# A change to a kernel

A Trainium2 kernel in raw Bass. Each change is traced through the code before it is run; then its result is given, and at the end why.

## The inputs

From the reference program:

~~~python
kernel_name = 'mk_flamingo_gated_d1_seqx_r8_b3ad37'
~~~

The reference program's inputs, by name, type and shape:

~~~text
x: float32 [4, 256, 256]
ctx_1024: float32 [4, 256, 128]
g_xattn: float32 [1]
g_ffn: float32 [1]
L0_xattn_in_proj_w: float32 [256, 128]
L0_xattn_conv_w: float32 [256, 4]
L0_xattn_conv_b: float32 [256]
L0_xattn_x_proj_w: float32 [40, 256]
L0_xattn_dt_proj_w: float32 [256, 8]
L0_xattn_dt_proj_b: float32 [256]
L0_xattn_A_log: float32 [256, 16]
L0_xattn_D: float32 [256]
L0_ffn_gate_w: float32 [8, 256]
L0_ffn_shared_wg: float32 [352, 256]
L0_ffn_shared_wu: float32 [352, 256]
L0_ffn_shared_wd: float32 [256, 352]
L0_ffn_exp_wg: float32 [8, 176, 256]
L0_ffn_exp_wu: float32 [8, 176, 256]
L0_ffn_exp_wd: float32 [8, 256, 176]
~~~

## The kernel

This version passes the check below.

~~~python
from contextlib import ExitStack
import numpy as np
import concourse.bass as bass
from concourse import mybir
F32 = mybir.dt.float32
BF16 = mybir.dt.bfloat16
U32 = mybir.dt.uint32
ALU = mybir.AluOpType
ACT = mybir.ActivationFunctionType
P = 128
B, L, D = 4, 256, 256
DM, DI, DS, DC, DR = 128, 256, 16, 4, 8
EH = DI // P
LH = L // P
KT = D // P
NE, FF = 8, 176
NU = NE + 2
FCAT = NU * FF
FB = (FCAT + P - 1) // P
LASTF = FCAT - (FB - 1) * P
SCALE = 2.5
EPS = 1e-5
PC_CONVW = 0
PC_CONVB = PC_CONVW + EH * DC
PC_DTB = PC_CONVB + EH
PC_D = PC_DTB + EH
PC_ALOG = PC_D + EH
PC_GX = PC_ALOG + EH * DS
PC_GF = PC_GX + 1
PC_IOTA = PC_GF + 1
NPC = PC_IOTA + NE
XROWS = 3 * 2 * DS
XM = XROWS + DR
DA_RING, DBU_RING, PROD_RING, HT_RING = 2, 3, 3, 3
STEPS = B * DS
SPLIT = (0, B - 1)
PARTS = [(b, lo, lo + n) for b in range(B) for n in ([1] if b in SPLIT else [LH]) for lo in range(0, LH, n)]
W = EH * L
UNITS = B * LH * NU
FIRST_UNIT = 5
UNITS_PER_STEP = (1.0, 1.3, 1.3, 1.3, 1.0)
GROUPS = [(0, 4), (4, 8), (8, 12), (12, FB)]
NG = len(GROUPS)
def group_last_unit(g):
    return (min(GROUPS[g][1] * P, FCAT) - 1) // FF
def part_end(p):
    b, lo, hi = PARTS[p]
    return b * DS + hi * DS // LH
def part_of(m):
    return next(p for p in range(len(PARTS)) if m < part_end(p))
def step_range(m):
    b, n = divmod(m, DS)
    if b not in SPLIT:
        return b, n, 1, 0, L
    half, k = divmod(n, DS // LH)
    return b, LH * k, LH, half * P, (half + 1) * P
def expert_schedule():
    at, room, step = {}, 0.0, 0
    for unit in range(UNITS):
        t = unit // NU
        first = next(part_end(p) for p, (b, lo, hi) in enumerate(PARTS) if t < b * LH + hi) + FIRST_UNIT
        if unit % NU >= 2:
            first += 2
        while step < first or room < 1.0:
            step += 1
            room = min(room, 0.99) + UNITS_PER_STEP[min(step // DS, B)]
        room -= 1.0
        at.setdefault(step, []).append(unit)
    return at
def schedule():
    before = {3: ([], ["project"], ["project_out"], []), 4: ([], [], [], ["tap0"]), 5: ([], [], [], ["tap1"]),
              6: ([], [], [], ["tap2"]), 7: ([], [], ["tanh_u"], ["silu_u"]), 8: ([], ["xproj"], ["xproj_out"], []),
              9: (["split0"], ["dt"], ["dt_out", "split1"], []),
              10: (["split2"], [], ["softplus"], ["split3"]), 11: ([], [], ["skip", "log_1"], ["log_2"]),
              12: (["delta"], [], [], [])}
    behind = {1: ([], [], [], ["gate_y"]), 2: ([], ["to_tokens"], ["residual"], ["stats"]),
              3: (["variance"], [], [], ["norm"]),
              4: ([], ["to_features"], ["to_features_out"], []), 5: ([], ["logits"], ["logits_out"], []),
              6: (["route0", "route1"], [], ["route2", "route3"], ["route4"]), 7: (["route5", "route6"], [], [], [])}
    order = [("load", 0)]
    for n in sorted(before):
        order += [(t, 0) for part in before[n] for t in part]
    order += [("first", 0), ("spread_b", 0), ("spread_b", 1), ("spread_b", 2)]
    unit_at = expert_schedule()
    for s in range(max(max(unit_at), STEPS + max(behind)) + 1):
        b, n = divmod(s, DS)
        units = unit_at.get(s, [])
        front, fill, read, follow = [], [], [], []
        for table, of, k in [(behind, p, s - part_end(p)) for p in range(len(PARTS))] + [(before, b + 1, n)]:
            if k in table and (table is behind or of < B):
                for a, part in zip((front, fill, read, follow), table[k]):
                    a += [(t, of) for t in part]
        if b < B:
            z = {0: "z_stats", 4: "z_norm", 6: "z_gate"} if b in SPLIT else {0: "z_stats", 12: "z_norm", 14: "z_gate"}
            if n in z:
                follow.append((z[n], b))
        if units:
            order.append(("up", units[0]))
        if s < STEPS:
            order.append(("spread_c", s))
        if 0 <= s + 3 < DS // 2:
            order.append(("spread_b", s + 3))
        if units and units[0]:
            order.append(("gate", units[0] - 1))
        if units:
            order.append(("hidden", units[0]))
        order += fill + front
        if s < STEPS:
            order.append(("scan", s))
        if units and units[0]:
            order.append(("mul", units[0] - 1))
        if 1 <= s <= STEPS:
            order.append(("prod", s - 1))
        order += read + follow
        for u in units[1:]:
            order += [("up", u), ("gate", u - 1), ("mul", u - 1), ("hidden", u)]
    order += [("gate", UNITS - 1), ("mul", UNITS - 1)]
    return order + [("flush", UNITS)]
def mixer(nc, ctxT, x, params, w_in, w_x, w_dt, w_gate, w_up, w_down, ident_in, sel_in, out):
    order = schedule()
    with ExitStack() as stack:
        def sb(name, shape, dt=F32):
            return stack.enter_context(nc.sbuf_tensor(name, shape, dt))
        def ps(name, shape, dt=F32):
            return stack.enter_context(nc.psum_tensor(name, shape, dt))
        def sem(name):
            return stack.enter_context(nc.semaphore(name))
        ctx_sb = sb("ctx_sb", [P, B, L])
        x_sb = sb("x_sb", [P, B, LH, D])
        par = sb("par", [P, NPC])
        win = sb("win", [P, DI])
        wx = sb("wx", [P, EH, XM])
        wdt = sb("wdt", [P, DI])
        wg = sb("wg", [P, KT, NE])
        wup = sb("wup", [P, KT, NU, 2 * FF])
        wdn = sb("wdn", [P, FB, D])
        ident = sb("ident", [P, P])
        sel = sb("sel", [P, 2 * DS, P], BF16)
        cwh = sb("cwh", [P, EH * DC + EH])
        aneg = sb("aneg", [P, EH * DS])
        aexp = sb("aexp", [P, EH * DS])
        gtanh = sb("gtanh", [P, 2])
        gates = sb("gates", [P, 2])
        minus_half = sb("minus_half", [P, B * LH])
        zst = sb("zst", [P, B * LH, 6])
        zmv = sb("zmv", [P, B * LH, 2])
        zve = sb("zve", [P, B * LH])
        zrs = sb("zrs", [P, B * LH])
        zn = sb("zn", [P, LH, L])
        zt = sb("zt", [P, LH, L])
        sz = sb("sz", [P, 2, LH, L])
        xh = sb("xh", [P, 2, EH, L])
        tu = sb("tu", [P, EH, L])
        u = sb("u", [P, 2, EH, L])
        xraw = sb("xraw", [P, EH, L])
        xdbl = sb("xdbl", [P, L])
        parts = sb("parts", [XROWS, 2, L], BF16)
        rest1 = sb("rest1", [2 * 2 * DS, L])
        rest2 = sb("rest2", [2 * DS, L])
        dabs = sb("dabs", [P, EH, L])
        dexp = sb("dexp", [P, EH, L])
        dln = sb("dln", [P, EH, L])
        drel = sb("drel", [P, EH, L])
        dy = sb("dy", [P, EH, L])
        dnc = sb("dnc", [P, EH, L])
        dsum = sb("dsum", [P, EH, L])
        delta = sb("delta", [P, 2, EH, L])
        du = sb("du", [P, 2, EH, L])
        uD = sb("uD", [P, 2, EH, L])
        bb = sb("bb", [P, 2, DS, L])
        dbu = sb("dbu", [P, DBU_RING, W])
        hs = sb("hs", [P, 2, W])
        prod = sb("prod", [P, PROD_RING, W])
        acc = sb("acc", [P, 2, W])
        carry = sb("carry", [P, DS // LH, LH * EH])
        ysum = sb("ysum", [P, EH, P])
        yg = sb("yg", [P, EH, L])
        x2 = x_sb
        st2 = sb("st2", [P, LH, 6])
        mv2 = sb("mv2", [P, LH, 2])
        ve2 = sb("ve2", [P, LH])
        rs2 = sb("rs2", [P, LH])
        hn = sb("hn", [P, LH, D])
        hnT = sb("hnT", [P, 2, KT, L])
        rex = sb("rex", [P, LH * NE])
        rs1 = sb("rs1", [P, LH * NE])
        score = sb("score", [P, LH * NE])
        top = sb("top", [P, LH, 8])
        topi = sb("topi", [P, LH, 8], U32)
        topf = sb("topf", [P, LH, 2])
        den = sb("den", [P, LH])
        rden = sb("rden", [P, LH])
        topw = sb("topw", [P, LH, 2])
        pick = sb("pick", [P, LH, 2, NE])
        wtok = sb("wtok", [P, 2, LH, NE])
        tg = sb("tg", [P, 2, FF])
        ag = sb("ag", [P, 2, FF])
        hcat = sb("hcat", [P, 2, FCAT])
        hT = sb("hT", [P, HT_RING, 4 * P])
        outb = sb("outb", [P, 2, D])
        brows = nc.dram_tensor("brows", (B, DS, L), F32).ap()
        psA = ps("psA", [P, DA_RING, W])
        psC = ps("psC", [P, 2, 512])
        psM = ps("psM", [P, 512])
        psU = ps("psU", [P, 2, 512])
        psD = ps("psD", [P, 2, D])
        d_par, d_ctx0, d_ctx, d_win, d_wx = sem("d_par"), sem("d_ctx0"), sem("d_ctx"), sem("d_win"), sem("d_wx")
        d_wdt, d_id, d_sel, d_x0, d_x = sem("d_wdt"), sem("d_id"), sem("d_sel"), sem("d_x0"), sem("d_x")
        d_wg, d_wup, d_wdn = sem("d_wg"), sem("d_wup"), sem("d_wdn")
        d_brow, d_bb = sem("d_brow"), sem("d_bb")
        d_out = [sem("d_out0"), sem("d_out1")]
        s_half, s_aexp, s_aneg, s_gt, s_gates = sem("s_half"), sem("s_aexp"), sem("s_aneg"), sem("s_gt"), sem("s_gates")
        s_mh, s_zero, s_odd = sem("s_mh"), sem("s_zero"), sem("s_odd")
        s_zst, s_zmv, s_zve, s_zrs, s_zn, s_zt, s_sz = (sem("s_zst"), sem("s_zmv"), sem("s_zve"), sem("s_zrs"),
                                                       sem("s_zn"), sem("s_zt"), sem("s_sz"))
        s_xin, s_xh, s_tap, s_tu, s_u = sem("s_xin"), sem("s_xh"), sem("s_tap"), sem("s_tu"), sem("s_u")
        s_xdbl, s_xd, s_hi, s_rest, s_parts = sem("s_xdbl"), sem("s_xd"), sem("s_hi"), sem("s_rest"), sem("s_parts")
        s_dtp, s_soft, s_dnc, s_del, s_delta, s_du, s_uD = (sem("s_dtp"), sem("s_soft"), sem("s_dnc"), sem("s_del"), sem("s_delta"),
                                                    sem("s_du"), sem("s_uD"))
        s_bps, s_bb, s_cps, s_dA, s_dbu = sem("s_bps"), sem("s_bb"), sem("s_cps"), sem("s_dA"), sem("s_dbu")
        s_scan, s_prod, s_add, s_nsum, s_carry = (sem("s_scan"), sem("s_prod"), sem("s_add"), sem("s_nsum"),
                                                     sem("s_carry"))
        s_ys, s_yg, s_yT, s_x2, s_st2, s_mv2, s_ve2, s_rs2 = (sem("s_ys"), sem("s_yg"), sem("s_yT"), sem("s_x2"),
                                                             sem("s_st2"), sem("s_mv2"), sem("s_ve2"), sem("s_rs2"))
        s_hn, s_hT2, s_hnT, s_log, s_rex, s_rt, s_w = (sem("s_hn"), sem("s_hT2"), sem("s_hnT"), sem("s_log"),
                                                       sem("s_rex"), sem("s_rt"), sem("s_w"))
        s_up, s_tanh, s_ag, s_mul, s_tr, s_ht, s_dn, s_fin = (sem("s_up"), sem("s_tanh"), sem("s_ag"), sem("s_mul"),
                                                             sem("s_tr"), sem("s_ht"), sem("s_dn"), sem("s_fin"))
        s_chain = sem("s_chain")
        Wh = cwh[:, 0:EH * DC].rearrange("p (h k) -> p h k", h=EH)
        def tile(ap, ns):
            return ap.rearrange("p (s h l) -> p s h l", s=ns, h=EH)
        def on_pe(m):
            return m < part_end(0)
        def added(m):
            return (s_nsum, m + 1) if on_pe(m) else (s_add, m + 1 - part_end(0))
        def carried(m):
            return DS // LH * SPLIT.index(m // DS) + m % (DS // LH) + 1
        def tiles(p):
            b, lo, hi = PARTS[p]
            return b, range(lo, hi), b * LH + hi
        def sums_before(p):
            return sum(b in SPLIT for b, lo, hi in PARTS[:p])
        def groups_after(unit, lag):
            u0 = unit - lag
            if u0 < 0 or u0 >= UNITS:
                return []
            t, j = divmod(u0, NU)
            return [NG * t + g for g in range(NG) if group_last_unit(g) == j]
        def finish_delta(engine, i):
            engine.wait_ge(s_dnc, i + 1)
            engine.wait_ge(s_soft, 6 * i + 5)
            engine.tensor_tensor(dsum[:, :, :], drel[:, :, :], dnc[:, :, :], ALU.subtract).then_inc(s_del, 1)
            engine.wait_ge(s_del, i + 1)
            engine.wait_ge(s_soft, 6 * i + 6)
            if i >= 2:
                engine.wait_ge(s_dA, DS * (i - 1))
                engine.wait_ge(s_dbu, DS * (i - 1))
            engine.tensor_tensor(delta[:, i % 2], dln[:, :, :], dsum[:, :, :], ALU.add).then_inc(s_delta, 1)
            engine.wait_ge(s_delta, i + 1)
            engine.wait_ge(s_u, i + 1)
            engine.tensor_tensor(du[:, i % 2], delta[:, i % 2], u[:, i % 2], ALU.mult).then_inc(s_du, 1)
        block = stack.enter_context(nc.Block())
        @block.sync
        def _(sp):
            sp.dma_start(ctx_sb[:, 0, :], ctxT[:, 0, :]).then_inc(d_ctx0, 16)
            sp.dma_start(wx[:, :, :], w_x).then_inc(d_wx, 16)
            sp.dma_start(sel[0:XROWS, :, :], sel_in).then_inc(d_sel, 16)
            sp.dma_start(x_sb[:, 0], x[0].rearrange("(h p) d -> p h d", p=P)).then_inc(d_x0, 16)
            sp.dma_start(ctx_sb[:, 1:B, :], ctxT[:, 1:B, :]).then_inc(d_ctx, 16)
            for b in range(1, B):
                sp.dma_start(x_sb[:, b], x[b].rearrange("(h p) d -> p h d", p=P)).then_inc(d_x, 16)
            sp.dma_start(wg[:, :, :], w_gate).then_inc(d_wg, 16)
            for k in range(KT):
                sp.dma_start(wup[:, k], w_up[:, k]).then_inc(d_wup, 16)
            sp.dma_start(wdn[:, 0:FB - 1, :], w_down[0:(FB - 1) * P].rearrange("(f p) d -> p f d", p=P)).then_inc(d_wdn, 16)
            sp.dma_start(wdn[0:LASTF, FB - 1, :], w_down[(FB - 1) * P:FCAT]).then_inc(d_wdn, 16)
            for task, i in order:
                if task == "xproj" and i >= 1:
                    sp.wait_ge(s_xd, i + 1)
                    sp.dma_start(brows[i], xdbl[0:DS, :]).then_inc(d_brow, 16)
                elif task == "dt" and i >= 1:
                    sp.wait_ge(d_brow, 16 * i)
                    if i >= 2:
                        sp.wait_ge(s_dbu, DS * (i - 1))
                    sp.dma_start(bb[:, i % 2], brows[i].unsqueeze(0).broadcast_to([P, DS, L])).then_inc(d_bb, 16)
                elif task in ("hidden", "flush"):
                    for unit in ([i] if task == "hidden" else range(UNITS, UNITS + 4)):
                        for g in groups_after(unit, 4):
                            t, q = divmod(g, NG)
                            if q == NG - 1:
                                b, h = divmod(t, LH)
                                sp.wait_ge(s_fin, t + 1)
                                sp.dma_start(out[b, h * P:(h + 1) * P, :], outb[:, t % 2, :]).then_inc(d_out[t % 2], 16)
            for q in d_out:
                sp.wait_ge(q, 16 * B * LH // 2)
        @block.tensor
        def _(pe):
            psM_read = []
            def take_misc(reader, value):
                if psM_read:
                    pe.wait_ge(*psM_read.pop())
                psM_read.append((reader, value))
            def spread_b(k):
                b = 2 * k // DS
                take_misc(s_bb, k + 1)
                pe.wait_ge(s_parts, b + 1)
                for i in range(2):
                    last = pe.matmul(psM[:, i * L:(i + 1) * L], sel[0:XROWS, (2 * k + i) % DS, :], parts[:, b % 2, :],
                                     start=True, stop=True)
                last.then_inc(s_bps, 1)
            for task, i in order:
                if task == "project":
                    take_misc(s_xh, (EH + 1) * (i + 1))
                    if i == 0:
                        pe.wait_ge(d_ctx0, 16)
                        pe.wait_ge(d_win, 16)
                    if i == 1:
                        pe.wait_ge(d_ctx, 16)
                    for h in range(EH):
                        last = pe.matmul(psM[:, h * L:(h + 1) * L], win[:, h * P:(h + 1) * P], ctx_sb[:, i, :],
                                         start=True, stop=True)
                    last.then_inc(s_xin, 1)
                elif task == "xproj":
                    take_misc(s_xd, i + 1)
                    if i == 0:
                        pe.wait_ge(d_wx, 16)
                    pe.wait_ge(s_u, i + 1)
                    for h in range(EH):
                        last = pe.matmul(psM[0:XM, 0:L], wx[:, h, :], u[:, i % 2, h, :], start=(h == 0), stop=(h == EH - 1))
                    last.then_inc(s_xdbl, 1)
                elif task == "dt":
                    take_misc(s_soft, 6 * i + 4)
                    if i == 0:
                        pe.wait_ge(d_wdt, 16)
                    pe.wait_ge(s_xd, i + 1)
                    for h in range(EH):
                        last = pe.matmul(psM[:, h * L:(h + 1) * L], wdt[XROWS:XM, h * P:(h + 1) * P],
                                         xdbl[XROWS:XM, :], start=True, stop=True)
                    last.then_inc(s_dtp, 1)
                elif task == "spread_b":
                    if i == 0:
                        pe.wait_ge(d_sel, 16)
                    spread_b(i)
                elif task == "spread_c":
                    b, s0, ns, l0, l1 = step_range(i)
                    if i == 0:
                        pe.wait_ge(d_sel, 16)
                    if i % DS == 0:
                        pe.wait_ge(s_parts, b + 1)
                    if i >= 2:
                        pe.wait_ge(s_prod, i - 1)
                    for j in range(ns):
                        last = pe.matmul(psC[:, i % 2, j * P:j * P + l1 - l0], sel[0:XROWS, DS + s0 + j, :],
                                         parts[:, b % 2, l0:l1], start=True, stop=True)
                    last.then_inc(s_cps, 1)
                elif task == "prod" and on_pe(i):
                    if i == 0:
                        pe.wait_ge(d_id, 16)
                    pe.wait_ge(s_prod, i + 1)
                    for j in range(LH):
                        last = pe.matmul(psD[:, 0, :], ident[:, :], prod[:, i % PROD_RING, j * EH * P:(j + 1) * EH * P],
                                         start=(i == 0 and j == 0), stop=(i == part_end(0) - 1 and j == LH - 1))
                    last.then_inc(s_nsum, 1)
                elif task == "to_tokens":
                    take_misc(s_x2, i + 1)
                    pe.wait_ge(s_yg, i + 1)
                    for lh in tiles(i)[1]:
                        for h in range(EH):
                            last = pe.transpose(psM[:, lh * D + h * P:lh * D + (h + 1) * P],
                                                yg[:, h, lh * P:(lh + 1) * P], ident[:, :])
                    last.then_inc(s_yT, 1)
                elif task == "to_features":
                    take_misc(s_hnT, i + 1)
                    pe.wait_ge(s_hn, tiles(i)[2])
                    for k in range(KT):
                        for lh in tiles(i)[1]:
                            last = pe.transpose(psM[:, k * L + lh * P:k * L + (lh + 1) * P],
                                                hn[:, lh, k * P:(k + 1) * P], ident[:, :])
                    last.then_inc(s_hT2, 1)
                elif task == "logits":
                    take_misc(s_rex, i + 1)
                    if i == 0:
                        pe.wait_ge(d_wg, 16)
                    pe.wait_ge(s_hnT, i + 1)
                    for lh in tiles(i)[1]:
                        for k in range(KT):
                            last = pe.matmul(psM[:, lh * NE:(lh + 1) * NE], hnT[:, tiles(i)[0] % 2, k, lh * P:(lh + 1) * P],
                                             wg[:, k, :], start=(k == 0), stop=(k == KT - 1))
                    last.then_inc(s_log, 1)
                if task in ("up", "flush"):
                    for unit in ([i] if task == "up" else range(UNITS, UNITS + 4)):
                        if unit < UNITS:
                            t, j = divmod(unit, NU)
                            b, lh = divmod(t, LH)
                            if unit == 0:
                                pe.wait_ge(d_wup, 16 * KT)
                            if j == 0:
                                pe.wait_ge(s_hnT, 1 + next(p for p in range(len(PARTS)) if t < tiles(p)[2]))
                            if unit >= 2:
                                pe.wait_ge(s_mul, unit - 1)
                            for k in range(KT):
                                last = pe.matmul(psU[:, unit % 2, 0:2 * FF], hnT[:, b % 2, k, lh * P:(lh + 1) * P],
                                                 wup[:, k, j, :], start=(k == 0), stop=(k == KT - 1))
                            last.then_inc(s_up, 1)
                        for g in groups_after(unit, 2):
                            t, q = divmod(g, NG)
                            take_misc(s_ht, g + 1)
                            pe.wait_ge(s_mul, unit - 1)
                            for f in range(*GROUPS[q]):
                                m = P if f < FB - 1 else LASTF
                                c = (f - GROUPS[q][0]) * P
                                last = pe.transpose(psM[0:m, c:c + P], hcat[:, t % 2, f * P:f * P + m], ident[:, :])
                            last.then_inc(s_tr, 1)
                        for g in groups_after(unit, 3):
                            t, q = divmod(g, NG)
                            if g == 0:
                                pe.wait_ge(d_wdn, 32)
                            if q == 0 and t >= 1:
                                pe.wait_ge(s_fin, t)
                            if q == 0 and t == 0:
                                pe.wait_ge(s_ys, 1)
                            pe.wait_ge(s_ht, g + 1)
                            for f in range(*GROUPS[q]):
                                m = P if f < FB - 1 else LASTF
                                c = (f - GROUPS[q][0]) * P
                                last = pe.matmul(psD[:, 0, :], hT[0:m, g % HT_RING, c:c + P], wdn[0:m, f, :],
                                                 start=(f == 0), stop=(f == FB - 1))
                            last.then_inc(s_dn, 1)
        @block.scalar
        def _(act):
            act.dma_start(par[:, :], params).then_inc(d_par, 16)
            act.dma_start(win[:, :], w_in).then_inc(d_win, 16)
            act.dma_start(wdt[XROWS:XM, :], w_dt).then_inc(d_wdt, 16)
            act.dma_start(ident[:, :], ident_in).then_inc(d_id, 16)
            def exps(m):
                b, s0, ns, l0, l1 = step_range(m)
                first = 0 if b in SPLIT else 1
                if m % DS == 0:
                    act.wait_ge(s_delta, b + 1)
                if m == 0:
                    act.wait_ge(s_aneg, 1)
                if first and m < DS + DA_RING:
                    act.wait_ge(s_zero, m - DS + 1)
                if m >= DA_RING:
                    act.wait_ge(s_scan, m - DA_RING + 1)
                dst = tile(psA[:, m % DA_RING], ns)
                for j in range(ns):
                    for h in range(EH):
                        last = act.activation(dst[:, j, h, first:], delta[:, b % 2, h, l0 + first:l1], ACT.Exp,
                                              scale=aneg[:, h * DS + s0 + j:h * DS + s0 + j + 1])
                last.then_inc(s_dA, 1)
            def copy_b(k):
                act.wait_ge(s_bps, k + 1)
                act.copy(bb[:, 0, 2 * k:2 * k + 2, :].rearrange("p s l -> p (s l)"), psM[:, :]).then_inc(s_bb, 1)
            for task, i in order:
                if task == "load":
                    act.wait_ge(d_par, 16)
                    act.activation(gtanh[:, :], par[:, PC_GX:PC_GX + 2], ACT.Tanh).then_inc(s_gt, 1)
                    act.activation(aexp[:, :], par[:, PC_ALOG:PC_ALOG + EH * DS], ACT.Exp).then_inc(s_aexp, 1)
                elif task == "project_out":
                    act.wait_ge(s_xin, i + 1)
                    if i == 0:
                        act.wait_ge(s_half, 1)
                    if i >= 2:
                        act.wait_ge(s_u, i - 1)
                    for h in range(EH):
                        act.activation(xh[:, i % 2, h, :], psM[:, h * L:(h + 1) * L], ACT.Identity,
                                       scale=Wh[:, h, DC - 1:DC],
                                       bias=cwh[:, EH * DC + h:EH * DC + h + 1]).then_inc(s_xh, 1)
                    if i >= 1:
                        act.wait_ge(s_tap, EH * (DC - 1) * i)
                    act.copy(xraw[:, :, :].rearrange("p h l -> p (h l)"), psM[:, :]).then_inc(s_xh, 1)
                elif task == "tanh_u":
                    act.wait_ge(s_tap, EH * (DC - 1) * (i + 1))
                    if i >= 1:
                        act.wait_ge(s_u, i)
                    act.activation(tu[:, :, :], xh[:, i % 2], ACT.Tanh).then_inc(s_tu, 1)
                elif task == "xproj_out":
                    act.wait_ge(s_xdbl, i + 1)
                    if i >= 1:
                        act.wait_ge(s_dtp, i)
                        act.wait_ge(s_rest, i)
                    if i >= 2:
                        act.wait_ge(d_brow, 16 * (i - 1))
                    act.copy(xdbl[0:XM, :], psM[0:XM, 0:L]).then_inc(s_xd, 1)
                    if i >= 2:
                        act.wait_ge(s_cps, DS * (i - 1))
                    if i == 2:
                        act.wait_ge(s_bps, DS // 2)
                    act.wait_ge(s_xd, i + 1)
                    act.copy(parts[:, i % 2, :], xdbl[0:XROWS, :]).then_inc(s_hi, 1)
                elif task == "dt_out":
                    act.wait_ge(s_dtp, i + 1)
                    if i >= 1:
                        act.wait_ge(s_delta, i)
                    for h in range(EH):
                        act.activation(dabs[:, h, :], psM[:, h * L:(h + 1) * L], ACT.Abs,
                                       bias=par[:, PC_DTB + h:PC_DTB + h + 1]).then_inc(s_soft, 1)
                    for h in range(EH):
                        last = act.activation(drel[:, h, :], psM[:, h * L:(h + 1) * L], ACT.Relu,
                                              bias=par[:, PC_DTB + h:PC_DTB + h + 1])
                        last.then_inc(s_soft, 1)
                elif task == "softplus":
                    act.preload_act_table_set("natural_log_exp_and_others")
                    act.wait_ge(s_soft, 6 * i + 2)
                    act.activation(dexp[:, :, :], dabs[:, :, :], ACT.Exp, scale=-1.0).then_inc(s_soft, 1)
                    act.wait_ge(s_soft, 6 * i + 5)
                    act.activation(dln[:, :, :], dexp[:, :, :], ACT.Ln, bias=1.0).then_inc(s_soft, 1)
                elif task == "skip":
                    if i >= 2:
                        act.wait_ge(*added(DS * (i - 2) + (part_end(0) if i - 2 in SPLIT else 0)))
                    if i == 2:
                        act.wait_ge(s_yg, 1)
                    for h in range(EH):
                        act.activation(uD[:, i % 2, h, :], u[:, i % 2, h, :], ACT.Copy,
                                       scale=par[:, PC_D + h:PC_D + h + 1]).then_inc(s_uD, 1)
                elif task == "spread_b":
                    copy_b(i)
                elif task == "first":
                    exps(0)
                elif task == "scan":
                    if i + 1 < B * DS:
                        exps(i + 1)
                elif task == "z_gate":
                    act.wait_ge(s_zn, LH * (i + 1))
                    if i >= 1:
                        act.wait_ge(s_sz, i)
                    act.activation(zt[:, :, :], zn[:, :, :], ACT.Tanh, scale=0.5).then_inc(s_zt, 1)
                elif task == "to_features_out":
                    b, lhs, _ = tiles(i)
                    act.wait_ge(s_hT2, i + 1)
                    if b >= 2:
                        act.wait_ge(s_up, LH * NU * (b - 1))
                    c = slice(lhs[0] * P, (lhs[-1] + 1) * P)
                    act.copy(hnT[:, b % 2, :, c], psM.rearrange("p (k l) -> p k l", k=KT)[:, :, c]).then_inc(s_hnT, 1)
                elif task == "logits_out":
                    act.wait_ge(s_log, i + 1)
                    if i >= 1:
                        act.wait_ge(s_w, i)
                    c = slice(tiles(i)[1][0] * NE, (tiles(i)[1][-1] + 1) * NE)
                    act.activation(rex[:, c], psM[:, c], ACT.Exp, scale=-1.0).then_inc(s_rex, 1)
                elif task == "gate":
                    act.wait_ge(s_up, i + 1)
                    if i >= 2:
                        act.wait_ge(s_ag, i - 1)
                    act.activation(tg[:, i % 2, :], psU[:, i % 2, 0:FF], ACT.Tanh, scale=0.5).then_inc(s_tanh, 1)
                if task in ("hidden", "flush"):
                    for unit in ([i] if task == "hidden" else range(UNITS, UNITS + 4)):
                        for g in groups_after(unit, 2):
                            q = g % NG
                            act.wait_ge(s_tr, g + 1)
                            if g >= HT_RING:
                                act.wait_ge(s_dn, g - HT_RING + 1)
                            full = sum(1 for f in range(*GROUPS[q]) if f < FB - 1) * P
                            last = act.copy(hT[:, g % HT_RING, 0:full], psM[:, 0:full])
                            if q == NG - 1:
                                last = act.copy(hT[0:LASTF, g % HT_RING, full:full + P], psM[0:LASTF, full:full + P])
                            last.then_inc(s_ht, 1)
        @block.vector
        def _(dve):
            links = [0]
            def link(ins):
                links[0] += 1
                ins.then_inc(s_chain, 1)
                dve.wait_ge(s_chain, links[0])
            def mul(unit):
                t, j = divmod(unit, NU)
                b, lh = divmod(t, LH)
                part = next(p for p in range(len(PARTS)) if t < tiles(p)[2])
                if j == 0 and t >= 2:
                    dve.wait_ge(s_tr, NG * (t - 1))
                dve.wait_ge(s_ag, unit + 1)
                dst = hcat[:, t % 2, j * FF:(j + 1) * FF]
                up = psU[:, unit % 2, FF:2 * FF]
                if j < 2:
                    last = dve.tensor_tensor(dst, ag[:, unit % 2, :], up, ALU.mult)
                else:
                    if j == 2:
                        dve.wait_ge(s_w, part + 1)
                    last = dve.scalar_tensor_tensor(dst, up, wtok[:, b % 2, lh, j - 2:j - 1], ag[:, unit % 2, :],
                                                    ALU.mult, ALU.mult)
                last.then_inc(s_mul, 1)
            def after_last():
                dve.wait_ge(s_chain, links[0])
            def chained(ins):
                links[0] += 1
                ins.then_inc(s_chain, 1)
            for task, i in order:
                if task == "load":
                    dve.memset(minus_half[:, :], -0.5).then_inc(s_mh, 1)
                    dve.wait_ge(d_par, 16)
                    dve.tensor_scalar(cwh[:, :], par[:, PC_CONVW:PC_DTB], 0.5, None, ALU.mult).then_inc(s_half, 1)
                    dve.wait_ge(s_gt, 1)
                    dve.tensor_scalar(gates[:, :], gtanh[:, :], 0.5, None, ALU.mult).then_inc(s_gates, 1)
                    dve.wait_ge(s_aexp, 1)
                    dve.tensor_scalar(aneg[:, :], aexp[:, :], -1.0, None, ALU.mult).then_inc(s_aneg, 1)
                elif task in ("tap0", "tap1", "tap2"):
                    k = int(task[-1])
                    back = DC - 1 - k
                    dve.wait_ge(s_xh, (EH + 1) * (i + 1))
                    if i == 0:
                        dve.wait_ge(s_half, 1)
                    for h in range(EH):
                        if k >= 1:
                            dve.wait_ge(s_tap, EH * ((DC - 1) * i + k - 1) + h + 1)
                        dve.scalar_tensor_tensor(xh[:, i % 2, h, back:L], xraw[:, h, 0:L - back],
                                                 Wh[:, h, k:k + 1], xh[:, i % 2, h, back:L],
                                                 ALU.mult, ALU.add).then_inc(s_tap, 1)
                elif task == "silu_u":
                    dve.wait_ge(s_tu, i + 1)
                    if i >= 2:
                        dve.wait_ge(s_uD, EH * (i - 1))
                        dve.wait_ge(s_du, i - 1)
                    dve.scalar_tensor_tensor(u[:, i % 2], tu[:, :, :], 1.0, xh[:, i % 2], ALU.add,
                                             ALU.mult).then_inc(s_u, 1)
                elif task[:-1] == "split":
                    m1, m2 = 2 * 2 * DS, 2 * DS
                    if task == "split0":
                        dve.wait_ge(s_hi, i + 1)
                        dve.tensor_tensor(rest1[:, :], xdbl[0:m1, :], parts[0:m1, i % 2, :], ALU.subtract).then_inc(s_rest, 1)
                    elif task == "split1":
                        dve.wait_ge(s_rest, i + 1)
                        chained(dve.tensor_copy(parts[0:m1, i % 2, :], rest1[:, :]))
                    elif task == "split2":
                        after_last()
                        chained(dve.tensor_tensor(rest2[:, :], rest1[0:m2, :], parts[0:m2, i % 2, :], ALU.subtract))
                    else:
                        after_last()
                        dve.tensor_copy(parts[0:m2, i % 2, :], rest2[:, :]).then_inc(s_parts, 1)
                elif task == "log_1":
                    dve.wait_ge(s_soft, 6 * i + 5)
                    chained(dve.tensor_scalar(dy[:, :, :], dexp[:, :, :], 1.0, None, ALU.add))
                elif task == "log_2":
                    after_last()
                    dve.scalar_tensor_tensor(dnc[:, :, :], dy[:, :, :], -1.0, dexp[:, :, :], ALU.add,
                                             ALU.subtract).then_inc(s_dnc, 1)
                elif task == "delta" and i == 0:
                    finish_delta(dve, i)
                elif task == "scan":
                    b, s0, ns, l0, l1 = step_range(i)
                    dve.wait_ge(s_dA, i + 1)
                    dve.wait_ge(s_dbu, i + 1)
                    if i >= 2:
                        dve.wait_ge(s_prod, i - 1)
                    if ns == 1:
                        dve.tensor_tensor_scan(hs[:, i % 2], psA[:, i % DA_RING], dbu[:, i % DBU_RING], 0.0,
                                               ALU.mult, ALU.add).then_inc(s_scan, 1)
                    else:
                        if l0:
                            dve.wait_ge(s_carry, carried(i))
                        for c in range(LH * EH):
                            r = slice(c * P, (c + 1) * P)
                            start = carry[:, s0 // LH, c:c + 1] if l0 else 0.0
                            last = dve.tensor_tensor_scan(hs[:, i % 2, r], psA[:, i % DA_RING, r],
                                                          dbu[:, i % DBU_RING, r], start, ALU.mult, ALU.add)
                        last.then_inc(s_scan, 1)
                        if b == 0 and i >= DS - DA_RING:
                            dve.wait_ge(s_scan, i + 1)
                            dve.memset(psA[:, i % DA_RING].rearrange("p (h l) -> p h l", h=EH)[:, :, 0:1],
                                       0.0).then_inc(s_zero, 1)
                elif task == "prod":
                    b, s0, ns, l0, l1 = step_range(i)
                    dve.wait_ge(s_scan, i + 1)
                    if ns > 1 and l0 == 0:
                        dve.tensor_copy(carry[:, s0 // LH, :],
                                        hs[:, i % 2].rearrange("p (c l) -> p c l", l=P)[:, :, P - 1]).then_inc(s_carry, 1)
                    dve.wait_ge(s_cps, i + 1)
                    if i >= PROD_RING:
                        dve.wait_ge(*added(i - PROD_RING))
                    c = psC[:, i % 2, 0:ns * (l1 - l0)].rearrange("p (s l) -> p s l", s=ns)
                    dve.tensor_tensor(tile(prod[:, i % PROD_RING], ns), tile(hs[:, i % 2], ns),
                                      c.unsqueeze(2).broadcast_to([P, ns, EH, l1 - l0]), ALU.mult).then_inc(s_prod, 1)
                elif task == "z_stats":
                    if i == 0:
                        dve.wait_ge(d_x0, 16)
                    if i == 1:
                        dve.wait_ge(d_x, 16 * (B - 1))
                    for h in range(LH):
                        dve.bn_stats(zst[:, i * LH + h, :], x_sb[:, i, h, :]).then_inc(s_zst, 1)
                    dve.wait_ge(s_zst, LH * (i + 1))
                    for h in range(LH):
                        dve.bn_aggr(zmv[:, i * LH + h, :], zst[:, i * LH + h, :]).then_inc(s_zmv, 1)
                elif task == "z_norm":
                    dve.wait_ge(s_zrs, i + 1)
                    dve.wait_ge(s_zmv, LH * (i + 1))
                    if i >= 1:
                        dve.wait_ge(s_zt, i)
                    for h in range(LH):
                        c = i * LH + h
                        dve.tensor_scalar(zn[:, h, :], x_sb[:, i, h, :], zmv[:, c, 0:1], zrs[:, c:c + 1],
                                          ALU.subtract, ALU.mult).then_inc(s_zn, 1)
                elif task == "z_gate":
                    dve.wait_ge(s_zt, i + 1)
                    dve.scalar_tensor_tensor(sz[:, i % 2], zt[:, :, :], 1.0, zn[:, :, :], ALU.add,
                                             ALU.mult).then_inc(s_sz, 1)
                elif task == "gate_y":
                    b, lhs, _ = tiles(i)
                    l0, l1 = lhs[0] * P, (lhs[-1] + 1) * P
                    dve.wait_ge(*added(part_end(i) - 1))
                    if b in SPLIT:
                        if i == 0:
                            dve.wait_ge(s_uD, EH)
                            a0, a1 = psD[:, 0, :].rearrange("p (h l) -> p h l", h=EH), uD[:, 0, :, l0:l1]
                        else:
                            a0, a1 = (tile(acc[:, i % 2], LH)[:, j] for j in range(LH))
                        dve.tensor_tensor(ysum[:, :, :], a0, a1, ALU.add).then_inc(s_ys, 1)
                        dve.wait_ge(s_ys, sums_before(i) + 1)
                        y = ysum[:, :, :]
                    else:
                        y = tile(acc[:, i % 2], 1)[:, 0]
                    dve.wait_ge(s_sz, b + 1)
                    if i >= 1:
                        dve.wait_ge(s_yT, i)
                    dve.tensor_tensor(yg[:, :, l0:l1], y, sz[:, b % 2, :, l0:l1], ALU.mult).then_inc(s_yg, 1)
                elif task == "residual":
                    b, lhs, _ = tiles(i)
                    r = slice(lhs[0], lhs[-1] + 1)
                    dve.wait_ge(s_yT, i + 1)
                    if i == 0:
                        dve.wait_ge(s_gates, 1)
                    dve.scalar_tensor_tensor(x2[:, b, r], psM.rearrange("p (h d) -> p h d", h=LH)[:, r], gates[:, 0:1],
                                             x_sb[:, b, r], ALU.mult, ALU.add).then_inc(s_x2, 1)
                elif task == "stats":
                    b, lhs, done = tiles(i)
                    dve.wait_ge(s_x2, i + 1)
                    for h in lhs:
                        dve.bn_stats(st2[:, h, :], x2[:, b, h, :]).then_inc(s_st2, 1)
                elif task == "variance":
                    b, lhs, done = tiles(i)
                    dve.wait_ge(s_st2, done)
                    if i >= 1:
                        dve.wait_ge(s_rs2, i)
                    for h in lhs:
                        dve.bn_aggr(mv2[:, h, :], st2[:, h, :]).then_inc(s_mv2, 1)
                elif task == "norm":
                    b, lhs, done = tiles(i)
                    dve.wait_ge(s_rs2, i + 1)
                    dve.wait_ge(s_mv2, done)
                    if i >= 1:
                        dve.wait_ge(s_hT2, i)
                    for h in lhs:
                        dve.tensor_scalar(hn[:, h, :], x2[:, b, h, :], mv2[:, h, 0:1], rs2[:, h:h + 1],
                                          ALU.subtract, ALU.mult).then_inc(s_hn, 1)
                elif task[:-1] == "route":
                    b, lhs, _ = tiles(i)
                    r = slice(lhs[0], lhs[-1] + 1)
                    c = slice(lhs[0] * NE, (lhs[-1] + 1) * NE)
                    if task == "route0":
                        dve.wait_ge(s_rex, i + 1)
                        chained(dve.tensor_scalar(rs1[:, c], rex[:, c], 1.0, None, ALU.add))
                        continue
                    after_last()
                    if task == "route1":
                        last = dve.reciprocal(score[:, c], rs1[:, c])
                    elif task == "route2":
                        for h in lhs:
                            last = dve.max(top[:, h, :], score[:, h * NE:(h + 1) * NE])
                    elif task == "route3":
                        for h in lhs:
                            last = dve.max_index(topi[:, h, :], top[:, h, :], score[:, h * NE:(h + 1) * NE])
                    elif task == "route4":
                        dve.tensor_copy(topf[:, r, :], topi[:, r, 0:2])
                        link(dve.scalar_tensor_tensor(den[:, r], top[:, r, 0], 1e-20, top[:, r, 1], ALU.add, ALU.add))
                        last = dve.reciprocal(rden[:, r], den[:, r])
                    elif task == "route5":
                        last = dve.scalar_tensor_tensor(topw[:, r, :], top[:, r, 0:2], SCALE,
                                                        rden[:, r].unsqueeze(2).broadcast_to([P, len(lhs), 2]),
                                                        ALU.mult, ALU.mult)
                    else:
                        for h in lhs:
                            for k in range(2):
                                last = dve.tensor_scalar(pick[:, h, k, :], par[:, PC_IOTA:PC_IOTA + NE],
                                                         topf[:, h, k:k + 1], topw[:, h, k:k + 1], ALU.is_equal, ALU.mult)
                        link(last)
                        dve.tensor_tensor(wtok[:, b % 2, r], pick[:, r, 0, :], pick[:, r, 1, :], ALU.add).then_inc(s_w, 1)
                        continue
                    chained(last)
                elif task == "mul":
                    mul(i)
                elif task == "gate":
                    dve.wait_ge(s_tanh, i + 1)
                    dve.scalar_tensor_tensor(ag[:, i % 2, :], tg[:, i % 2, :], 1.0, psU[:, i % 2, 0:FF], ALU.add,
                                             ALU.mult).then_inc(s_ag, 1)
                if task in ("hidden", "flush"):
                    for unit in ([i] if task == "hidden" else range(UNITS, UNITS + 4)):
                        for g in groups_after(unit, 4):
                            t, q = divmod(g, NG)
                            if q == NG - 1:
                                b, lh = divmod(t, LH)
                                dve.wait_ge(s_dn, g + 1)
                                if t >= 2:
                                    dve.wait_ge(d_out[t % 2], 16 * (t // 2))
                                dve.scalar_tensor_tensor(outb[:, t % 2, :], psD[:, 0, :], gates[:, 1:2],
                                                         x2[:, b, lh, :], ALU.mult, ALU.add).then_inc(s_fin, 1)
        @block.gpsimd
        def _(pool):
            def times_b(m):
                b, s0, ns, l0, l1 = step_range(m)
                if m % DS == 0:
                    pool.wait_ge(s_du, b + 1)
                if m < DS // LH:
                    pool.wait_ge(s_bb, m + 1)
                if b >= 1 and m % DS == 0:
                    pool.wait_ge(d_bb, 16 * b)
                if m >= DBU_RING:
                    pool.wait_ge(s_scan, m - DBU_RING + 1)
                shape = [P, ns, EH, l1 - l0]
                pool.tensor_tensor(tile(dbu[:, m % DBU_RING], ns),
                                   du[:, b % 2, :, l0:l1].unsqueeze(1).broadcast_to(shape),
                                   bb[:, b % 2, s0:s0 + ns, l0:l1].unsqueeze(2).broadcast_to(shape),
                                   ALU.mult).then_inc(s_dbu, 1)
            for task, i in order:
                if task == "spread_b" and i == 0:
                    times_b(0)
                elif task == "scan":
                    if i + 1 < STEPS:
                        times_b(i + 1)
                elif task == "delta" and i >= 1:
                    finish_delta(pool, i)
                elif task == "prod" and not on_pe(i):
                    b, s0, ns, l0, l1 = step_range(i)
                    p = part_of(i)
                    dst, new = tile(acc[:, p % 2], ns), tile(prod[:, i % PROD_RING], ns)
                    pool.wait_ge(s_prod, i + 1)
                    if s0 == 0:
                        pool.wait_ge(s_uD, EH * (b + 1))
                        if p >= 2:
                            pool.wait_ge(s_yg, p - 1)
                        if ns > 1:
                            pool.tensor_copy(dst[:, 1], new[:, 1]).then_inc(s_odd, 1)
                        last = pool.tensor_tensor(dst[:, 0], uD[:, b % 2, :, l0:l1], new[:, 0], ALU.add)
                    else:
                        pool.wait_ge(*added(i - 1))
                        if ns > 1:
                            pool.wait_ge(s_odd, sums_before(p))
                        last = pool.tensor_tensor(acc[:, p % 2], acc[:, p % 2], prod[:, i % PROD_RING], ALU.add)
                    last.then_inc(s_add, 1)
                elif task == "z_stats":
                    pool.wait_ge(s_zmv, LH * (i + 1))
                    if i == 0:
                        pool.wait_ge(s_mh, 1)
                    c = slice(i * LH, (i + 1) * LH)
                    pool.tensor_scalar(zve[:, c], zmv[:, c, 1], EPS, None, ALU.add).then_inc(s_zve, 1)
                    pool.wait_ge(s_zve, i + 1)
                    pool.tensor_tensor(zrs[:, c], zve[:, c], minus_half[:, c], ALU.pow).then_inc(s_zrs, 1)
                elif task == "variance":
                    b, lhs, done = tiles(i)
                    r = slice(lhs[0], lhs[-1] + 1)
                    pool.wait_ge(s_mv2, done)
                    if i >= 1:
                        pool.wait_ge(s_hn, tiles(i - 1)[2])
                    pool.tensor_scalar(ve2[:, r], mv2[:, r, 1], EPS, None, ALU.add).then_inc(s_ve2, 1)
                    pool.wait_ge(s_ve2, i + 1)
                    pool.tensor_tensor(rs2[:, r], ve2[:, r], minus_half[:, 0:len(lhs)], ALU.pow).then_inc(s_rs2, 1)
def kernel(**inputs):
    import concourse.bacc as bacc
    import ml_dtypes
    from concourse.bass_utils import run_bass_kernel_spmd
    a = {k: np.asarray(v) for k, v in inputs.items()}
    def halves(w):
        return w.reshape(w.shape[0], -1, P).transpose(2, 1, 0)
    def channels(w):
        return w.reshape(EH, P, -1).transpose(1, 0, 2).reshape(P, -1)
    params = np.concatenate([
        channels(a["L0_xattn_conv_w"]), channels(a["L0_xattn_conv_b"]), channels(a["L0_xattn_dt_proj_b"]),
        channels(a["L0_xattn_D"]), channels(a["L0_xattn_A_log"]),
        np.broadcast_to(a["g_xattn"].reshape(1, 1), (P, 1)), np.broadcast_to(a["g_ffn"].reshape(1, 1), (P, 1)),
        np.broadcast_to(np.arange(NE, dtype=np.float32), (P, NE))], axis=1)
    wx = a["L0_xattn_x_proj_w"]
    gate = np.concatenate([a["L0_ffn_shared_wg"].reshape(2, FF, D), a["L0_ffn_exp_wg"]])
    up = np.concatenate([a["L0_ffn_shared_wu"].reshape(2, FF, D), a["L0_ffn_exp_wu"]])
    both = np.concatenate([gate, up], axis=1)
    rows = np.arange(XROWS) % (2 * DS)
    arrays = {
        "ctxT": a["ctx_1024"].transpose(2, 0, 1),
        "x": a["x"],
        "params": params,
        "w_in": a["L0_xattn_in_proj_w"].T,
        "w_x": halves(np.concatenate([wx[DR:], wx[DR:], wx[DR:], wx[:DR]])),
        "w_dt": a["L0_xattn_dt_proj_w"].T,
        "w_gate": halves(a["L0_ffn_gate_w"]),
        "w_up": both.reshape(NU, 2 * FF, KT, P).transpose(3, 2, 0, 1),
        "w_down": np.concatenate([a["L0_ffn_shared_wd"].T, a["L0_ffn_exp_wd"].transpose(0, 2, 1).reshape(NE * FF, D)]),
        "ident": np.eye(P, dtype=np.float32),
        "sel": np.broadcast_to((rows[:, None] == np.arange(2 * DS))[:, :, None], (XROWS, 2 * DS, P)).astype(ml_dtypes.bfloat16),
    }
    arrays = {f"in_{k}": np.ascontiguousarray(v) for k, v in arrays.items()}
    nc = bacc.Bacc("TRN2", target_bir_lowering=False, num_devices=1)
    args = [nc.dram_tensor(k, v.shape, mybir.dt.from_np(v.dtype), kind="ExternalInput").ap() for k, v in arrays.items()]
    out = nc.dram_tensor("out_0", (B, L, D), F32, kind="ExternalOutput").ap()
    mixer(nc, *args, out)
    return run_bass_kernel_spmd(nc, [arrays], core_ids=[0]).results[0]["out_0"]
~~~

## The check

Each version is built for the chip and then run in the instruction-level simulator with its race detector on. The run must end, and the outputs must be finite and agree with the reference within bounds. A version can fail by a data race, a semaphore race, a deadlock, NaN or inf, wrong values, a read of memory that it has not written, or a refusal by the build. The simulator fills memory that was never written with NaN and refuses most reads of bytes that still belong to an earlier tile.

## Change 1, to the kernel above

~~~diff
--- before.py
+++ after.py
@@ -33,12 +33,12 @@
 XM = XROWS + DR
 DA_RING, DBU_RING, PROD_RING, HT_RING = 2, 3, 3, 3
 STEPS = B * DS
-SPLIT = (0, B - 1)
+SPLIT = tuple(range(B))
 PARTS = [(b, lo, lo + n) for b in range(B) for n in ([1] if b in SPLIT else [LH]) for lo in range(0, LH, n)]
 W = EH * L
 UNITS = B * LH * NU
 FIRST_UNIT = 5
-UNITS_PER_STEP = (1.0, 1.3, 1.3, 1.3, 1.0)
+UNITS_PER_STEP = (1.0, 1.25, 1.25, 1.25, 1.0)
 GROUPS = [(0, 4), (4, 8), (8, 12), (12, FB)]
 NG = len(GROUPS)
 def group_last_unit(g):
@@ -435,13 +435,13 @@
             act.dma_start(ident[:, :], ident_in).then_inc(d_id, 16)
             def exps(m):
                 b, s0, ns, l0, l1 = step_range(m)
-                first = 0 if b in SPLIT else 1
+                first = 0 if l0 else 1
                 if m % DS == 0:
                     act.wait_ge(s_delta, b + 1)
                 if m == 0:
                     act.wait_ge(s_aneg, 1)
-                if first and m < DS + DA_RING:
-                    act.wait_ge(s_zero, m - DS + 1)
+                if m % DS < DA_RING:
+                    act.wait_ge(s_zero, DA_RING * b + m % DS + 1)
                 if m >= DA_RING:
                     act.wait_ge(s_scan, m - DA_RING + 1)
                 dst = tile(psA[:, m % DA_RING], ns)
@@ -588,6 +588,8 @@
                 ins.then_inc(s_chain, 1)
             for task, i in order:
                 if task == "load":
+                    for slot in range(DA_RING):
+                        dve.memset(psA[:, slot].rearrange("p (c l) -> p c l", l=P)[:, :, 0:1], 0.0).then_inc(s_zero, 1)
                     dve.memset(minus_half[:, :], -0.5).then_inc(s_mh, 1)
                     dve.wait_ge(d_par, 16)
                     dve.tensor_scalar(cwh[:, :], par[:, PC_CONVW:PC_DTB], 0.5, None, ALU.mult).then_inc(s_half, 1)
@@ -643,7 +645,7 @@
                     dve.wait_ge(s_dbu, i + 1)
                     if i >= 2:
                         dve.wait_ge(s_prod, i - 1)
-                    if ns == 1:
+                    if l0 == 0:
                         dve.tensor_tensor_scan(hs[:, i % 2], psA[:, i % DA_RING], dbu[:, i % DBU_RING], 0.0,
                                                ALU.mult, ALU.add).then_inc(s_scan, 1)
                     else:
@@ -655,9 +657,9 @@
                             last = dve.tensor_tensor_scan(hs[:, i % 2, r], psA[:, i % DA_RING, r],
                                                           dbu[:, i % DBU_RING, r], start, ALU.mult, ALU.add)
                         last.then_inc(s_scan, 1)
-                        if b == 0 and i >= DS - DA_RING:
+                        if i % DS >= DS - DA_RING and b < B - 1:
                             dve.wait_ge(s_scan, i + 1)
-                            dve.memset(psA[:, i % DA_RING].rearrange("p (h l) -> p h l", h=EH)[:, :, 0:1],
+                            dve.memset(psA[:, i % DA_RING].rearrange("p (c l) -> p c l", l=P)[:, :, 0:1],
                                        0.0).then_inc(s_zero, 1)
                 elif task == "prod":
                     b, s0, ns, l0, l1 = step_range(i)
~~~

### Trace

1. The diff, in order.
- `SPLIT` becomes (0,1,2,3): `PARTS`, `step_range`, `carried`, `sums_before`, the z tables and `skip` waits change. Batches 1 and 2 now take the two-state, half-length form.
- `UNITS_PER_STEP`: 1.3 becomes 1.25, which moves expert units between steps.
- `exps`: `first` depends on `l0`; the `s_zero` wait covers the first two steps of every batch.
- DVE `load`: two memsets on `psA` slots 0 and 1, each incrementing `s_zero`.
- DVE `scan`: one 512-long scan whenever `l0 == 0`.
- The memset after a scan now runs for steps 14 and 15 of batches 0 to 2, on four columns (c = 0..3) at stride 128.

2. Part arithmetic. `PARTS` has eight entries and `part_end` gives 8, 16, 24, 32, 40, 48, 56, 64. `tiles(p)` ends in p+1, and `sums_before(p)` is p. Step 16 yields (b 1, s0 0, ns 2, 0, 128), step 23 yields s0 14, and step 24 yields s0 0 with l0 128. All 16 states and both halves are covered. Shapes [P,2,2,128] fill W = 512.

3. Does the long scan reset at each block? `dst[:, j, h, first:]` with `first` = 1 leaves columns 0, 128, 256 and 384 of the slot alone. If these hold 0, the scan computes 0*state + dbu there, the right start for each (state, h) sequence. The input slice `delta[..., l0 + 1:l1]` has 127 elements, matching the output. The reset is numerically correct provided the zeros are present.

4. Who writes the zeros first? The `load` memsets cover slot 0 (count 1) and slot 1 (count 2). `exps(0)` waits 2*0+0+1 = 1 and `exps(1)` waits 2. Steps 2 to 7 write only columns from 1, so the zeros survive. `scan` 0 waits `s_dA` 1, which follows ACT's wait on `s_zero` 1, so even the DVE write-then-read is ordered by semaphores. VectorE may write fp32 to PSUM, as the Trainium skill's PSUM page states. No NaN reaches the first scan.

5. Later batches. Step 8 has `first` = 0 and overwrites slot 0's zeros; it waits `s_scan` 7, so scan 6 is done. After scan 14 DVE waits `s_scan` 15 and memsets slot 0 (count 3); after scan 15, slot 1 (count 4). `exps(16)` waits 2*1+0+1 = 3 and `exps(17)` waits 4. Batch 2 uses 5 and 6 from steps 30 and 31; batch 3 uses 7 and 8 from steps 46 and 47. At 62 and 63, `b < B - 1` is false and no one needs zeros. The counts agree throughout.

6. Could ACT meet DVE in one PSUM bank? Each `psA` slot is 512 fp32, one 2 KiB bank. During the memset of slot 0 after scan 14, ACT may write `exps(15)` in slot 1. Its next write to slot 0, `exps(16)`, waits for both `s_scan` 15 and `s_zero` 3. The Trainium skill's PSUM page calls for semaphore protection by bank and quadrant; that is present, at startup too.

7. `carry`: each batch copies at its first eight `prod` tasks, 8 increments. `carried(24)` = 8*1+0+1 = 9, `carried(31)` = 16, `carried(63)` = 32. The write at step 16 into entry 0 follows scan 8's read: `prod` 16 waits `s_scan` 17. The copied column P-1 of each c = s*2+h block matches the `carry[:, s0 // LH, c]` reader. Nothing is left open here.

8. Pool accumulation. Part 0 stays on PE with 8 `s_nsum`. Every part from 1 on does one `s_odd` copy; later steps wait `s_odd` p, exactly the count so far. Part 2 begins with `s_yg` 1, freeing `acc` slot 0; part 3 waits 2 and so on, supplied by `gate_y` at part_end(p-2)+1, some steps earlier. `added(m)` = m-7 still matches one `s_add` per step.

9. `gate_y`: parts 1 to 7 sum the two state lanes of `acc` into `ysum` and wait `s_ys` i+1, one increment per part. The preceding `residual` waits `s_yT`, so the old `ysum` read finished before the next write. `skip` for i = 3 waits `added(24)` = 17, the second-half seed of batch 1, which is the last reader of `uD[1]`. For i = 2, `added(8)` and `s_yg` 1 cover batch 0. These waits free the correct buffers.

10. `x2 = x_sb` is in place: does `residual` overwrite x before normalisation? Batch 1's first residual is at step 26; `z_norm` is at 20 and `z_gate` at 22, because the z table also follows `SPLIT`. `z_gate` waits `s_zt`, which follows `s_zn`. `gate_y` at 25 needs `s_sz` 2, supplied at 22. `sz` slot 0 is rewritten at 38, after part 1's read at 17. This ordering holds.

11. `psM` collisions: behind tasks with `fill` fall at n = 2, 4, 5 and at 10, 12, 13; before tasks at 3, 8, 9. No step holds two, and each `take_misc` waits the preceding reader, which lies earlier in the shared list. The `up` transposes of a step's first unit are read in `hidden` before the fill; those of a further unit come, with their `hidden`, after the fill and its read. No cycle arises.

12. Expert timing. Tile 0 starts at 8+5 = 13; tile 1 not before 21, tile 2 not before 29, tile 3 not before 37. At one unit per step up to 16 and 1.25 after, units 0 to 19 are out near step 30 and units 20 to 39 near step 46. `to_features_out` of part 4 at step 44 needs `s_up` 20, and part 6 at step 60 needs 40; both are issued earlier. `logits`, `route6` (end+7) and j = 2 `mul` keep their order, since `first += 2`. `wtok` slot 0 is rewritten at 47 after tile 0's muls, slot 1 at 63 after tile 2's.

13. Rings. `bb` waits `s_dbu` 16(i-1), `parts` waits `s_cps` 16(i-1), `delta` waits `s_dA` 16(i-1); steps per batch remain 16, so all hold. `times_b` needs `s_bb` only for batch 0 and `d_bb` 16b otherwise. The batch-wide loads still cover both halves. Statistics of part i use `s_st2`, `s_mv2`, `s_hn` at i+1, one increment per tile.

14. Weighing: no fault was found. The riskiest new access is `exps(16)` leaving four zero columns in a bank that DVE has just cleared; `act.wait_ge(s_zero, DA_RING * b + m % DS + 1)` closes it with value 3. The forecast is a pass.

Verdict before the run: it passes the check (chance of passing: 93 in 100).

### Result

The version passed the check.

## Why change 1 passed

A near version failed with a data race:

~~~text
PsumBankConflict: PSUM bank conflict (core 0): Activation WRITE(psA) and the earlier DVE WRITE(psA) both use PSUM bank 0, partitions 0-31, and nothing orders them: the earlier instruction is DVE instruction #131 and engine Activation is only synchronized with DVE instructions through #130.
Prior Instruction I-2205 : DVE Memset wait:S[s_scan]>=15 out=[dt.float32@psA_set:[[1024, 128], [256, 2]]] mode=Const constant=0  update:S[s_zero]++1
Current Instruction I-1240 : ACT Activation wait:S[s_scan]>=15 out=[dt.float32@psA_set:[[1024, 128], [1, 128]]] in=[dt.float32@delta_set+512:[[1024, 128], [1, 128]], 0, dt.float32@aneg_set:[[32, 128], [1, 1]], 0] func=ActivationFunctionType.Exp 
~~~

From that version to this one (the hunks that bear on the fault; 3 others are left out):

~~~diff
--- before.py
+++ after.py
@@ -436,11 +436,11 @@
             def exps(m):
                 b, s0, ns, l0, l1 = step_range(m)
-                first = 0 if b in SPLIT else 1
+                first = 0 if l0 else 1
                 if m % DS == 0:
                     act.wait_ge(s_delta, b + 1)
                 if m == 0:
                     act.wait_ge(s_aneg, 1)
-                if first and m < DS + DA_RING:
-                    act.wait_ge(s_zero, m - DS + 1)
+                if m % DS < DA_RING:
+                    act.wait_ge(s_zero, DA_RING * b + m % DS + 1)
                 if m >= DA_RING:
                     act.wait_ge(s_scan, m - DA_RING + 1)
@@ -656,7 +658,7 @@
                                                           dbu[:, i % DBU_RING, r], start, ALU.mult, ALU.add)
                         last.then_inc(s_scan, 1)
-                        if b == 0 and i >= DS - DA_RING:
+                        if i % DS >= DS - DA_RING and b < B - 1:
                             dve.wait_ge(s_scan, i + 1)
-                            dve.memset(psA[:, i % DA_RING].rearrange("p (h l) -> p h l", h=EH)[:, :, 0:1],
+                            dve.memset(psA[:, i % DA_RING].rearrange("p (c l) -> p c l", l=P)[:, :, 0:1],
                                        0.0).then_inc(s_zero, 1)
                 elif task == "prod":
~~~

The easiest place to break is the handover of a `psA` bank from batch to batch. After scan 14 DVE waits `s_scan` 15 and clears four columns of slot 0. `exps(16)` writes that bank next. Its ring wait is also `s_scan` 15, so it orders ACT after the scan but not after the memset.

`act.wait_ge(s_zero, DA_RING * b + m % DS + 1)` supplies the missing edge. The two load memsets give counts 1 and 2, and the memsets after scans 14 and 15 give 3 and 4. `exps(16)` waits for 3 and `exps(17)` for 4. Batches 2 and 3 use 5, 6 and 7, 8.

The message shows the gap. The 128-column ACT write for batch 1 shows that batch 1 is in `SPLIT` in the near version, so `first = 0 if b in SPLIT else 1` gives 0 there and the `if first and` wait, which could only fire for steps 16 and 17, is dead. The memset still ran for batch 0. The reported ACT write reads `delta_set+512`, writes all 128 columns and carries only `s_scan>=15`, which fits `exps(16)`. The DVE memset updates `s_zero`, for which nothing waited.

The message gives the deciding rule: a PSUM bank, not an address, must be ordered. The Trainium skill's PSUM page gives the same rule per bank and quadrant. `first = 0 if l0 else 1` also keeps ACT off the cleared columns, so the single scan restarts at each block.

The trace in hindsight. The forecast was right, and steps 5 and 6 decided it: they name the pair that the near run reported and the wait that orders it. Step 8 is false in "freeing `acc` slot 0": part 0 accumulates in `psD`, so part 2 is that slot's first user; real reuse starts with part 3, which waits `s_yg` 2. Step 12's "near step 46" is late. Running `expert_schedule` puts unit 19 at step 28 and unit 39 at step 44, still before the uses at 44 and 60, where the counts 20 and 40 are needed. The pass settles the doubts on deadlock, carry order and the in-place `x2` for the simulator; no chip run is shown.

To carry over. When a second engine patches a PSUM ring slot after its consumer, check that the next producer is ordered after the patch (here by the patch's own semaphore, `s_zero`), since the consumer's count, raised before the patch, does not cover it. When a flag that guards such a wait changes meaning, check that the wait is still reached in every batch that has the patch.
